# A change to a kernel

A Trainium2 kernel in raw Bass. Each change is traced through the code before it is run; then its result is given, and at the end why.

## The inputs

From the reference program:

~~~python
kernel_name = 'mk_gnn_preln_d1_gnn_r32_a22cc9'
_drawn_inputs = setup_inputs
def setup_inputs(seed: int=0):
    np.random.seed(seed)
    _w = jnp.asarray
    def _rec_inputs():
        import jax
        import jax.numpy as jnp
        _gk = jax.random.key(seed)
        x = -0.000202 + 1 * jax.random.normal(jax.random.fold_in(_gk, 1), (50000, 128), jnp.float32)
        src = jax.random.randint(jax.random.fold_in(_gk, 2), (25000,), 0, 50000, jnp.int32)
        dst = jnp.minimum((50000 * jax.random.uniform(jax.random.fold_in(_gk, 3), (25000,)) ** 2.0).astype(jnp.int32), 49999)
        _o = jnp.argsort(dst, stable=True)
        src = src[_o]
        dst = dst[_o]
        edge_weight = jax.random.uniform(jax.random.fold_in(_gk, 12), (25000,), jnp.float32, 0.0, 0.999998)
        return (x, src, dst, edge_weight)
    x, src, dst, edge_weight = _rec_inputs()
    def _L0_gnn_setup():
        import jax, jax.numpy as jnp
        import numpy as np
        N, E, H = (50000, 25000, 128)
        LN_EPS = 1e-05
        def layer_norm(x, gamma, beta):
            mu = jnp.mean(x, axis=-1, keepdims=True)
            var = jnp.mean((x - mu) ** 2, axis=-1, keepdims=True)
            return (x - mu) * jax.lax.rsqrt(var + LN_EPS) * gamma + beta
        key = jax.random.key(seed)
        ks = jax.random.split(key, 8)
        sc = 1.0 / np.sqrt(2 * H)
        return {'x': jax.random.normal(ks[0], (N, H), dtype=jnp.float32), 'edge_index': jax.random.randint(ks[1], (2, E), 0, N, dtype=jnp.int64), 'edge_weights': jax.random.uniform(ks[2], (E,), dtype=jnp.float32), 'msg_w': jax.random.normal(ks[3], (2 * H, H), dtype=jnp.float32) * sc, 'msg_b': jnp.zeros((H,), jnp.float32), 'msg_g': jnp.ones((H,), jnp.float32), 'msg_beta': jnp.zeros((H,), jnp.float32), 'upd_w': jax.random.normal(ks[4], (2 * H, H), dtype=jnp.float32) * sc, 'upd_b': jnp.zeros((H,), jnp.float32), 'upd_g': jnp.ones((H,), jnp.float32), 'upd_beta': jnp.zeros((H,), jnp.float32), 'gate_w': jax.random.normal(ks[5], (H, 1), dtype=jnp.float32) / np.sqrt(H), 'gate_b': jnp.zeros((1,), jnp.float32)}
    _L0_gnn_all = _L0_gnn_setup()
    _L0_gnn_in = {k: v for k, v in _L0_gnn_all.items() if k in ('msg_w', 'msg_b', 'msg_g', 'msg_beta', 'upd_w', 'upd_b', 'upd_g', 'upd_beta', 'gate_w', 'gate_b')}
    del _L0_gnn_all
    return {'x': x, 'src': src, 'dst': dst, 'edge_weight': edge_weight, 'L0_gnn_msg_w': _L0_gnn_in['msg_w'], 'L0_gnn_msg_b': _L0_gnn_in['msg_b'], 'L0_gnn_msg_g': _L0_gnn_in['msg_g'], 'L0_gnn_msg_beta': _L0_gnn_in['msg_beta'], 'L0_gnn_upd_w': _L0_gnn_in['upd_w'], 'L0_gnn_upd_b': _L0_gnn_in['upd_b'], 'L0_gnn_upd_g': _L0_gnn_in['upd_g'], 'L0_gnn_upd_beta': _L0_gnn_in['upd_beta'], 'L0_gnn_gate_w': _L0_gnn_in['gate_w'], 'L0_gnn_gate_b': _L0_gnn_in['gate_b']}
def setup_inputs(seed=0):
    import zlib
    import numpy as np
    out = dict(_drawn_inputs(seed))
    spreads = {'L0_gnn_msg_b': (0.0, 0.659),
     'L0_gnn_msg_g': (1.0, 0.6),
     'L0_gnn_msg_beta': (0.0, 0.8),
     'L0_gnn_upd_b': (0.0, 0.1),
     'L0_gnn_upd_g': (1.0, 0.2),
     'L0_gnn_upd_beta': (0.0, 0.276)}
    factors = {}
    for name, (base, spread) in spreads.items():
        noise = np.random.default_rng([zlib.crc32(name.encode()), seed]).standard_normal(out[name].shape)
        drawn = base * np.exp(spread * noise) if base else spread * noise
        out[name] = jnp.asarray(drawn.astype(out[name].dtype))
    for name, factor in factors.items():
        out[name] = (out[name] * factor).astype(out[name].dtype)
    return out
~~~

## The kernel

This version passes the check below. Parts that the changes do not touch are left out, as marked.

~~~python
from contextlib import ExitStack
import concourse.bass as bass
from concourse import mybir
N, E, H = 50000, 25000, 128
P = 128
# ... lines 6 to 11 stand in the diff
FULL = E // J
# ... lines 13 to 15 left out
EARLY = 5
# ... lines 17 to 22 stand in the diff
XS = 8
# ... lines 24 to 26 left out
ALU, ACT, AX = mybir.AluOpType, mybir.ActivationFunctionType, mybir.AxisListType
class Group:
    def __init__(self, at, turn=None, un=0, bases=None):
        self.at, self.turn, self.un, self.bases = at, turn, un, bases
    def back(self, k):
        return Group(self.at - k, self.turn, self.un, self.bases)
    def times(self, c, d=0):
        return c * self.at + d if self.turn is None else self.turn * (c * self.un) + (c * self.at + d)
    def rounds(self, c, d=0, ring=4):
        a = c * (self.at // ring) + d
        return a if self.turn is None else self.turn * (c * self.un // ring) + a
class Steps:
    def __init__(self, sem, per):
        self.sem, self.per, self.eng, self.g, self.n = sem, per, None, None, 0
    def begin(self, eng, g):
        self.eng, self.g, self.n = eng, g, 0
# ... lines 43 to 46 left out
    def wait(self):
        self.eng.wait_ge(self.sem, self.g.times(self.per, self.n))
    def after(self, eng, g, n=None):
        eng.wait_ge(self.sem, g.times(self.per, self.per if n is None else n))
def run_steps(eng, step, n_groups, skew, lead, un, first=0, beside=None):
    turns = (n_groups - 1 - lead) // un
    stop = lead + turns * un
    for s in range(first, lead):
        step(Group(s))
    with eng.Fori(0, turns) as i:
        bases = {}
        for u in range(un):
            step(Group(lead + u, i, un, bases))
    for s in range(stop, n_groups + skew):
        step(Group(s))
        if beside is not None and s >= n_groups:
            beside(Group(s - n_groups))
def live(g, n_groups):
    return g.turn is not None or 0 <= g.at < n_groups
def beyond(g, n):
    return g.turn is not None or g.at >= n
def build(nc, x, src, dst, edge_weight, msg_w, msg_b, msg_g, msg_beta, upd_w, upd_b, upd_g, upd_beta,
          gate_w, gate_b, out):
    ctx = ExitStack()
    nc.disable_value_cache = True
    with ctx:
        def sb(name, shape, dt=f32):
            return ctx.enter_context(nc.sbuf_tensor(name, shape, dt))
        def sem(name):
            return ctx.enter_context(nc.semaphore(name))
        def sem4(name):
            return [sem(f"{name}{i}") for i in range(4)]
        sums_dram = nc.dram_tensor("running_sums", (EPAD, H), f32).ap()
        sorted_dram = nc.dram_tensor("sorted_edges", (EPAD, 4), i32).ap()
# ... lines 81 to 128 stand in the diff
        w_f = cont_wb[:, J:2 * J]
# ... lines 130 to 156 left out
        stage_r, stage_e = spare[:, 5 * J:5 * J + 1], spare[:, 5 * J + 4:5 * J + 8]
# ... lines 158 to 164 stand in the diff
        s_memset = sem("edge_pads_set")
        s_const = sem("constants_built")
        s_prep = sem("prep_done_by_vector")
# ... lines 168 to 173 stand in the diff
        s_stage = sem("sort_row_staged")
        s_row = sem("sort_row_written")
        s_back = sem("sorted_edges_loaded")
        s_fall = sem("vector_steps_of_sort")
        s_x = [sem(f"x_loaded{i}") for i in range(XS)]
# ... lines 179 to 184 left out
        def stages(kind, names):
            return {n: Steps(sem(f"{kind}_{n}"), per) for n, per in names.items()}
        common = {
            "stats": 2,
# ... lines 189 to 203 stand in the diff
        tl.update(stages("tail", {"msg": 1, "sum": 1, "aflip": 1, "at": 1}))
        ed = stages("edge", {**common, "stats": 4, "h": 2, "ht": 1,
# ... lines 206 to 213 left out
                             "msg": 1,
# ... lines 215 to 220 stand in the diff
                return rows4(ring[:, a:a + n * H])
# ... lines 222 to 229 left out
        def one_mark(L, eng, g, ins):
            L.begin(eng, g)
            L.mark(ins)
        def row_stats(L, g, rows, at):
            for m in range(rows.shape[1]):
                last = nc.vector.bn_stats(st[:, g.at % 4, at + m, :], rows[:, m, :])
            return last
        def aggregate(L, g, n):
            for m in range(n):
                last = nc.vector.bn_aggr(mv[:, (g.at + 1) % 4, m, :], st[:, g.at % 4, m, :])
# ... lines 240 to 252 left out
        def logs(act, d, s, k, scale=1.0):
            one_mark(d["ln"], act, s, nc.scalar.activation(lnv[:, s.at % 4, 0:k], mv[:, s.at % 4, 0:k, 1], ACT.Ln,
# ... lines 255 to 260 stand in the diff
            d["rstd"].after(dve, g.back(-1))
# ... lines 262 to 264 left out
        def h_rows(g, dest, rows, at):
            s4 = (g.at + 1) % 4
            for m in range(rows.shape[1]):
# ... lines 268 to 283 stand in the diff
                ed["post"].after(act, g)
                L.begin(act, g)
                L.mark(nc.scalar.activation(e1[:, b, :], ge[:, g.at % 2, :], ACT.Ln, bias=1.0))
# ... lines 287 to 300 stand in the diff
                d["post"].after(dve, g)
                L.begin(dve, g)
                L.mark(nc.vector.tensor_scalar(e1[:, b, 0:n], ge[:, g.at % 2, 0:n], 1.0, None, ALU.add))
            elif which == 1:
                L.wait()
                L.mark(nc.vector.reciprocal(gt[:, b, 0:n], e1[:, b, 0:n]))
# ... lines 307 to 312 stand in the diff
        def over_rows(v, n=G):
            return v[:, :].unsqueeze(1).to_broadcast([P, n, H])
        def by_std(t, prod, slot, at, row, n=G, before_last=None):
            for k in range(n):
                if k == n - 1 and before_last is not None:
                    before_last()
# ... lines 319 to 331 stand in the diff
            sp.wait_ge(s_memset, 1)
            for dest, a, landed in ((dst_i, dst, s_dst), (src_i, src, s_e), (w_f, edge_weight, s_e)):
                for lo, hi in ((0, WIDE), (WIDE, FULL)):
                    sp.dma_start(dest[lo:hi, :], a[lo * J:hi * J].rearrange("(p j) -> p j", j=J)).then_inc(landed, 16)
# ... lines 336 to 343 left out
            def node_step(s):
# ... lines 345 to 349 left out
                if live(g, NG):
                    nd["final"].after(sp, g)
                    if g.turn is None and g.at == NG - 1:
                        q = g.back(1)
                        sp.wait_ge(s_st[q.at % 4], q.rounds(16, 16))
                    sp.dma_start(rows(out, g), o[:, g.at % 4]).then_inc(s_st[g.at % 4], 16)
            for g in range(XS):
# ... lines 357 to 362 stand in the diff
                ed["sum"].after(sp, g)
                c = g.times(G)
                v = sums_v[:, c:c + G, :] if g.turn is None else sums_v[:, bass.ds(c, G), :]
                sp.dma_start(v, acc[:, g.at % 4]).then_inc(s_sums[g.at % 4], 16)
            run_steps(sp, edge_step, EG, 0, 9, 4)
            for i in range(4):
                sp.wait_ge(s_st[i], 16 * len(range(i, NG, 4)))
                sp.wait_ge(s_sums[i], 16 * len(range(i, EG, 4)))
                sp.wait_ge(s_scat[i], 16 * G * len(range(i, EG, 4)))
            sp.wait_ge(s_to, 16)
        @block.gpsimd
        def _(pool):
# ... lines 375 to 380 stand in the diff
                                    pattern=[[1, P]], channel_multiplier=-1)
# ... lines 382 to 451 left out
                pool.wait_ge(ed["final"].sem, g + 1)
# ... lines 453 to 461 left out
            pool.wait_ge(tl["final"].sem, 1)
# ... lines 463 to 465 left out
        def _(dve):
            prep_n = [0]
            def link(ins):
                prep_n[0] += 1
                ins.then_inc(s_prep, 1)
                dve.wait_ge(s_prep, prep_n[0])
# ... lines 472 to 478 stand in the diff
            dve.wait_ge(s_const, 2)
            def node_step(s):
                g = s.back(4)
                fin, new = live(g, NG), live(s, NG)
                if fin:
                    gain(dve, nd, g, 0)
                if new:
                    dve.wait_ge(s_x[s.at % XS], s.rounds(16, 16, XS))
                    L = nd["stats"]
# ... lines 488 to 492 left out
                if fin:
# ... lines 494 to 521 stand in the diff
                link(nc.vector.tensor_scalar(dbl, ones[:, :], dst_f[:, J - 1:J], None, ALU.mult))
# ... lines 523 to 592 left out
            dve.wait_ge(s_prep_pe, 4)
# ... lines 594 to 611 stand in the diff
            link(nc.vector.tensor_tensor(bias[0:1, 2, :], bias[0:1, 1, :], bias_b[0:1, 1, :], ALU.subtract))
            nc.vector.tensor_copy(bias_b[0:1, 2, :], bias[0:1, 2, :]).then_inc(s_bsplit, 1)
# ... lines 614 to 648 left out
            def edge_step(s):
                g, m = s.back(7), s.back(4)
                fin, new, summing = live(g, EG), live(s, EG), live(m, EG)
# ... lines 652 to 660 left out
                if new:
                    dve.wait_ge(s_gsrc[s.at % 4], s.rounds(G * 16, G * 16))
                    at = slot_base(dve, s)
                    L = ed["stats"]
# ... lines 665 to 671 stand in the diff
                if live(q, EG):
                    if beyond(q, 4):
# ... lines 674 to 688 stand in the diff
                    L.mark(row_stats(L, s, slot(s, 1, at), G))
# ... lines 690 to 704 left out
                for k in range(G):
# ... lines 706 to 711 left out
                    if fin:
                        last = mix_row(g, k, h_dst[:, (g.at + NG) % XS], slot(g, 1, fat), o[:, g.at % 4])
                    if new and k in (0, 2):
                        L.wait()
                        moment(L, s, 2 * G, k // 2)
                if fin:
                    one_mark(ed["mix"], dve, g, last)
# ... lines 719 to 725 stand in the diff
                L = tl["stats"]
# ... lines 727 to 730 left out
                elif s.at == 2:
                    L.wait()
                    L.mark(nc.vector.bn_aggr(tail_mv[:, 0, :], tail_st[:, :]))
                elif s.at == 4:
# ... lines 735 to 741 stand in the diff
            for k in range(3):
                gain(dve, tl, z, k, 1)
            tl["gain"].after(dve, z)
# ... lines 745 to 773 stand in the diff
                    nd["post"].after(act, s.back(4))
# ... lines 775 to 779 left out
                if live(g, NG):
# ... lines 781 to 794 stand in the diff
                if live(s.back(7), EG):
# ... lines 796 to 800 left out
                if live(g, EG):
                    ed["flip"].after(act, g)
                    nc.scalar.activation(ht_src[:, g.at % 2, :], pt[:, 0, :], ACT.Copy)
                rstds(act, ed, s, 4 * G)
                if live(g, EG):
                    one_mark(ed["ht"], act, g, nc.scalar.activation(ht_dst[:, (g.at + NG) % 4, :], pt[:, 1, :], ACT.Copy))
# ... lines 807 to 815 stand in the diff
                if live(g, EG):
# ... lines 817 to 826 left out
                    gates(act, s.back(6), 1)
# ... lines 828 to 839 stand in the diff
                if s.at == 3:
                    tl["stats"].after(act, z)
                    tail_std(0)
                elif s.at == 5:
# ... lines 844 to 859 stand in the diff
                for k in range(rows.shape[1]):
                    last = nc.tensor.transpose(dest[:, k * H:(k + 1) * H], rows[:, k, :], ident[:, :])
                return last
            def put_bias(dest, lo, hi):
                n = dest.shape[1]
                nc.tensor.matmul(dest, ones3[:, :], bias3[:, lo:hi].unsqueeze(1).to_broadcast([3, n, hi - lo]),
# ... lines 866 to 871 stand in the diff
            pe.wait_ge(s_prep, VIOLATIONS)
            nc.tensor.matmul(pm[0:1, 2, 0:1], col[:, 2:3], ones[:, 0:1], start=True, stop=True).then_inc(s_prep_pe, 1)
            pe.wait_ge(s_prep, BORDERS2)
            spread(pm[:, 0, :], dbf)
            spread(pm[:, 1, :], dbl).then_inc(s_prep_pe, 1)
            pe.wait_ge(s_prep, MATRICES)
# ... lines 878 to 899 stand in the diff
                    one_mark(ed["aflip"], pe, g, flip(pa[:, :], acc[:, g.at % 4]))
                g = s.back(2)
                if live(g, EG):
# ... lines 903 to 908 stand in the diff
                                         start=False, stop=False)
                        last = nc.tensor.matmul(pm[:, k, :], ht_dst[:, (g.at + NG) % 4, k * H:(k + 1) * H], w_all[:, 1, :],
                                                start=False, stop=k == G - 1)
# ... lines 912 to 930 stand in the diff
                    flip(pt[:, 0, :], hrow[:, (g.at + NG) % 4])
# ... lines 932 to 941 stand in the diff
            tl["h"].after(pe, z)
            nc.tensor.transpose(pt[:, 0, 0:H], tail_h, ident[:, :]).then_inc(tl["flip"].sem, 1)
            pe.wait_ge(tl["sum"].sem, 1)
# ... lines 945 to 954 stand in the diff
# ... lines 955 to 967 left out
~~~

## The check

Each version is built for the chip and then run in the instruction-level simulator with its race detector on. The run must end, and the outputs must be finite and agree with the reference within bounds. A version can fail by a data race, a semaphore race, a deadlock, NaN or inf, wrong values, a read of memory that it has not written, or a refusal by the build. The simulator fills memory that was never written with NaN and refuses most reads of bytes that still belong to an earlier tile.

## Change 1, to the kernel above

~~~diff
--- before.py
+++ after.py
@@ -6,6 +6,7 @@
 G = 4
 NG = -(-N // (P * G))
 LAST_BASE = N - P * G
+LAST_IN_PM = max(g for g in range(NG) if g % 4 == 2)
 J = 196
 EG = J // G
 EPAD = P * J
@@ -17,6 +18,7 @@
 AHEAD = 8
 REFILLED = 36
 EPS = 1e-5
+ROOT = float(H) ** 0.5
 FAR = float(1 << 20)
 NO_NODE = 1 << 17
 EUN = 8
@@ -81,48 +83,53 @@
         ring = sb("ring", [P, RING * 2 * G * H])
         work = sb("work", [P, 14 * G * H])
         o = work[:, 0:4 * G * H].rearrange("p (a k h) -> p a k h", a=4, h=H)
-        t_buf = work[:, 4 * G * H:8 * G * H].rearrange("p (a k h) -> p a k h", a=4, h=H)
-        ht_dst = work[:, 8 * G * H:12 * G * H].rearrange("p (a f) -> p a f", a=4)
-        ht_src = work[:, 12 * G * H:14 * G * H].rearrange("p (a f) -> p a f", a=2)
+        t_buf = work[:, 4 * G * H:6 * G * H].rearrange("p (a k h) -> p a k h", a=2, h=H)
+        ht_dst = work[:, 6 * G * H:10 * G * H].rearrange("p (a f) -> p a f", a=4)
+        ht_src = work[:, 10 * G * H:12 * G * H].rearrange("p (a f) -> p a f", a=2)
+        dev_t = work[0:G + 1, 12 * G * H + 2 * H:13 * G * H].rearrange("p (a h) -> p a h", a=2)
+        shifts = work[0:G + 1, 13 * G * H:14 * G * H]
         hrow = sb("hrow", [P, 4, G, H])
         acc = sb("acc", [P, 4, G, H])
         at_ = sb("at", [P, 2, G * H])
         xload = sb("xload", [P, XS, G, H])
-        junk = sb("junk", [P, 2, G, H], bf16)
+        junk = sb("junk", [P, 2, H], bf16)
         w_all = sb("w_all", [P, 4, H])
-        w_u1 = sb("w_u1", [P, H + 1])
+        w_y = sb("w_y", [P, 2, H])
         g_msg = sb("g_msg", [P, H])
         be_msg = sb("be_msg", [P, H])
         g_upd = sb("g_upd", [P, H])
-        be_upd = sb("be_upd", [P, H])
         ident = sb("ident", [P, P])
         ones = hrow[:, 0, 0, :]
         below = hrow[:, 0, 1, :]
         above = hrow[:, 0, 2, :]
-        bias = hrow[0:1, 1:3, :, :].rearrange("p a b h -> p (a b h)")[:, 0:3 * (2 * H + 1)].rearrange(
-            "p (c h) -> p c h", c=3)
-        bias_sum = sb("bias_sum", [1, 2])
-        bias_b = hrow[0:1, 3, :, :].rearrange("p b h -> p (b h)").bitcast(bf16)[:, 0:3 * (2 * H + 1)].rearrange(
-            "p (c h) -> p c h", c=3)
-        bias3 = sb("bias3", [3, 2 * H + 1], bf16)
+        bias = hrow[0:1, 1:3, :, :].rearrange("p a b h -> p (a b h)")[:, 0:6 * H].rearrange("p (c h) -> p c h", c=3)
+        bias_u = hrow[0:1, 3, 3, :]
+        bias_sum = sb("bias_sum", [1, 4])
+        bias_b = hrow[0:1, 3, 0:3, :].rearrange("p b h -> p (b h)").bitcast(bf16).rearrange("p (c h) -> p c h", c=3)
+        bias3 = sb("bias3", [3, 2 * H], bf16)
         ones3 = sb("ones3", [3, P], bf16)
+        wsum = sb("wsum", [P, 4])
         wmean = sb("wmean", [P, 4])
+        wturn = sb("wturn", [P, 2])
         st = sb("st", [P, 4, 2 * G, 6])
         mv = sb("mv", [P, 4, 16, 2])
         lnv = sb("lnv", [P, 4, 16])
         rs = sb("rs", [P, 4, 16])
+        dev = sb("dev", [P, 4, G])
         s_dif = sb("s_dif", [P, 2 * G])
         s_var = sb("s_var", [P, 2 * G])
         tail_mv = sb("tail_mv", [P, 2, 2])
         tail_st = sb("tail_st", [P, 6])
         tail_ln = sb("tail_ln", [P, 2])
         tail_rs = sb("tail_rs", [P, 2])
+        tail_dev = sb("tail_dev", [P, 1])
         tail_nb = sb("tail_nb", [P, 1])
         nb = sb("nb", [P, 4, 2 * G])
         ge = sb("ge", [P, 2, G])
         e1 = sb("e1", [P, 4, G])
         gt = sb("gt", [P, 4, G])
         omg = sb("omg", [P, 4, G])
+        grs = sb("grs", [P, 4, G])
         src_i = sb("src_i", [P, J], i32)
         cont_wb = sb("cont_wb", [P, 2 * J])
         dst_i = cont_wb[:, 0:J].bitcast(i32)
@@ -158,7 +165,9 @@
         pt = ctx.enter_context(nc.psum_tensor("pt", [P, 2, G * H], f32))
         pm = ctx.enter_context(nc.psum_tensor("pm", [P, G, H], f32))
         pa = ctx.enter_context(nc.psum_tensor("pa", [P, G * H], f32))
-        py = ctx.enter_context(nc.psum_tensor("py", [P, 2, G, 2 * H], f32))
+        pu = ctx.enter_context(nc.psum_tensor("pu", [P, 2, G * H], f32))
+        pq = ctx.enter_context(nc.psum_tensor("pq", [P, G, H], f32))
+        pd = ctx.enter_context(nc.psum_tensor("pd", [P, G * H], f32))
         s_w = sem("weights_loaded")
         s_dst = sem("targets_loaded")
         s_e = sem("edges_loaded")
@@ -168,6 +177,7 @@
         s_prep_pe = sem("prep_done_by_tensor")
         s_wready = sem("weights_centred")
         s_b3 = sem("bias_parts_placed")
+        s_zero = sem("shift_rows_zeroed")
         s_bsplit = sem("bias_parts_split")
         s_key = sem("sort_keys_loaded")
         s_rank = sem("edges_ranked")
@@ -189,15 +199,16 @@
             "nb": 1,
             "gain": 3,
             "mix": 1,
-            "gamma": 1, "beta": 1,
+            "grs": 1, "t": 1,
             "ln": 1, "rstd": 1,
             "h": 1,
             "ht": 1,
             "post": 1,
-            "relu": 1,
+            "dev": 1,
             "final": 1,
             "flip": 1,
             "upd": 1,
+            "devt": 1, "shift": 1,
         }
         nd = stages("node", common)
         tl = stages("tail", common)
@@ -215,6 +226,8 @@
                              "aflip": 1})
         def rows4(v):
             return v.rearrange("p (k h) -> p k h", h=H)
+        node_u = [rows4(pu[:, 0, :]), rows4(pu[:, 1, :]), pm[:, :, :], rows4(pa[:, :])]
+        edge_u = node_u[0:2]
         def slot(g, part, base=None, n=G):
             if g.turn is None:
                 a = (g.at % RING) * 2 * G * H + part * G * H
@@ -255,6 +268,7 @@
                                                            bias=eps_col[:, :], scale=scale))
         def rstds(act, d, s, k):
             act.wait_ge(d["ln"].sem, s.times(1, 1))
+            nc.scalar.activation(dev[:, s.at % 4, :], lnv[:, s.at % 4, k - G:k], ACT.Exp, scale=0.5)
             one_mark(d["rstd"], act, s, nc.scalar.activation(rs[:, s.at % 4, 0:k], lnv[:, s.at % 4, 0:k], ACT.Exp,
                                                              scale=-0.5))
         def minus_mean(dve, d, g, n, factor=-1.0):
@@ -268,16 +282,21 @@
                 last = nc.scalar.activation(dest[:, m, :], rows[:, m, :], ACT.Relu, bias=nb[:, s4, at + m:at + m + 1],
                                             scale=rs[:, s4, at + m:at + m + 1])
             return last
-        def squares(prod, slot, at, n=G, j=0, scale=float(H) ** -0.5):
+        def squares(prod, slot, at, n=G, j=0, scale=1.0 / ROOT, width=H):
             for k in range(n):
-                last = nc.scalar.activation(junk[:, j, k, :], prod[:, k, 0:H], ACT.Square, scale=scale,
+                last = nc.scalar.activation(junk[:, j, 0:width], prod[:, k, 0:width], ACT.Square, scale=scale,
                                             accum_out=mv[:, slot, at + k, 1:2])
             return last
-        def post(act, d, g, slot, at, n=G, scale=float(H) ** -0.5):
+        def post(act, d, g, slot, at, n=G, scale=1.0 / ROOT):
             d["upd"].after(act, g)
-            squares(py[:, g.at % 2], slot, at, n, 0, scale)
-            one_mark(d["post"], act, g, nc.scalar.activation(ge[:, g.at % 2, 0:n], py[:, g.at % 2, 0:n, H], ACT.Exp,
+            squares(pq, slot, at, n, 0, scale, H - 1)
+            one_mark(d["post"], act, g, nc.scalar.activation(ge[:, g.at % 2, 0:n], pq[:, 0:n, H - 1], ACT.Exp,
                                                              scale=-1.0))
+        def dev_row(act, d, g, n=G):
+            d["devt"].after(act, g)
+            if beyond(g, 2):
+                d["shift"].after(act, g.back(2))
+            one_mark(d["dev"], act, g, nc.scalar.activation(dev_t[0:n, g.at % 2, :], pd[0:n, 0:H], ACT.Copy))
         def gates(act, g, which):
             L, b = ed["gate"], g.at % 4
             if which == 0:
@@ -287,14 +306,6 @@
             else:
                 L.wait()
                 L.mark(nc.scalar.activation(gt[:, b, :], e1[:, b, :], ACT.Exp, scale=-1.0))
-        def gated_relu(act, d, g, n=G, first=0, done=True):
-            if first == 0:
-                d["beta"].after(act, g)
-            for k in range(first, n):
-                last = nc.scalar.activation(t_buf[:, g.at % 4, k, :], t_buf[:, g.at % 4, k, :], ACT.Relu,
-                                            scale=gt[:, g.at % 4, k:k + 1])
-            if done:
-                one_mark(d["relu"], act, g, last)
         def gain(dve, d, g, which, n=G):
             L, b = d["gain"], g.at % 4
             if which == 0:
@@ -307,6 +318,14 @@
             else:
                 L.wait()
                 L.mark(nc.vector.tensor_scalar(omg[:, b, 0:n], gt[:, b, 0:n], -1.0, 1.0, ALU.mult, ALU.add))
+        def scaled_gate(dve, d, g, slot, at):
+            one_mark(d["grs"], dve, g, nc.vector.tensor_tensor(grs[:, g.at % 4, :], gt[:, g.at % 4, :],
+                                                               rs[:, slot, at:at + G], ALU.mult))
+        def rectified(dve, d, g, u):
+            d["shift"].after(dve, g)
+            d["grs"].after(dve, g)
+            one_mark(d["t"], dve, g, nc.vector.scalar_tensor_tensor(
+                t_buf[:, g.at % 2], u, 0.0, grs[:, g.at % 4, :].unsqueeze(2).to_broadcast([P, G, H]), ALU.max, ALU.mult))
         def mix_row(g, k, h, xr, dest):
             return nc.vector.scalar_tensor_tensor(dest[:, k, :], h[:, k, :], omg[:, g.at % 4, k:k + 1], xr[:, k, :],
                                                   ALU.mult, ALU.add)
@@ -319,13 +338,13 @@
                 last = nc.vector.scalar_tensor_tensor(t[:, k, :], prod[:, k, 0:H], rs[:, slot, at + k:at + k + 1],
                                                       row[:, :], ALU.mult, ALU.mult)
             return last
-        def beta(dve, d, g, t, by, n=G, name="beta", after="gamma"):
-            d[after].after(dve, g)
-            one_mark(d[name], dve, g, nc.vector.tensor_tensor(t, t, over_rows(by, n), ALU.add))
+        def beta_m(dve, g, t):
+            ed["gamma_m"].after(dve, g)
+            one_mark(ed["beta_m"], dve, g, nc.vector.tensor_tensor(t, t, over_rows(be_msg), ALU.add))
         def final(eng, vec, d, g, dest, n=G):
             d["mix"].after(eng, g)
-            d["relu"].after(eng, g)
-            one_mark(d["final"], eng, g, vec.tensor_tensor(dest, dest, t_buf[:, g.at % 4, 0:n, :], ALU.add))
+            d["t"].after(eng, g)
+            one_mark(d["final"], eng, g, vec.tensor_tensor(dest, dest, t_buf[:, g.at % 2, 0:n, :], ALU.add))
         block = ctx.enter_context(nc.Block())
         @block.sync
         def _(sp):
@@ -357,6 +376,8 @@
                 node_step(Group(g))
             sp.wait_ge(s_bsplit, 1)
             sp.dma_start(bias3[:, :], bias_b[0:1, :, :]).then_inc(s_b3, 16)
+            sp.dma_start(shifts[G:G + 1, :].rearrange("p (k h) -> p k h", h=H),
+                         bias_u.unsqueeze(1).to_broadcast([1, G, H])).then_inc(s_b3, 16)
             run_steps(sp, node_step, NG, XS, 9, 8, first=XS)
             sums_v = sums_dram.rearrange("(p j) h -> p j h", j=J)
             def edge_step(g):
@@ -375,6 +396,7 @@
             nc.gpsimd.memset(ones[:, :], 1.0)
             nc.gpsimd.memset(eps_col[:, :], EPS)
             nc.gpsimd.memset(ones3[:, :], 1.0)
+            nc.gpsimd.memset(dev_t[:, :, :], 1.0)
             nc.gpsimd.iota(tidx[:, 2:3], [[0, 1]], base=0, channel_multiplier=J).then_inc(s_const, 1)
             pool.wait_ge(s_const, 1)
             nc.gpsimd.affine_select(out=ident[:, :], in_=ones[:, :], compare_op=ALU.is_equal, fill=0.0, base=0,
@@ -472,7 +494,9 @@
             nc.vector.memset(src_i[:, :], 0)
             nc.vector.memset(dst_i[:, :], NO_NODE)
             nc.vector.memset(w_f[:, :], 0.0).then_inc(s_memset, 1)
+            nc.vector.memset(shifts[:, :], 0.0).then_inc(s_zero, 1)
             nc.vector.memset(cont[:, :], 0.0)
+            nc.vector.memset(w_y[:, 1, H - 1:H], 0.0)
             nc.vector.memset(mv[:, :, :, :], 1.0)
             link(nc.vector.memset(ones_j, 1.0))
             dve.wait_ge(s_dst, 3 * 16)
@@ -494,28 +518,30 @@
                     gain(dve, nd, g, 2)
                 if live(s.back(1), NG):
                     minus_mean(dve, nd, s.back(1), G)
+                if fin:
+                    nd["rstd"].after(dve, s)
+                    scaled_gate(dve, nd, g, s.at % 4, G)
+                f = s.back(5)
+                if live(f, NG):
+                    final(dve, nc.vector, nd, f, o[:, f.at % 4])
                 if new:
                     L.begin(dve, s)
                     L.mark(row_stats(L, s, xload[:, s.at % XS, 2:4], 2))
                 if fin:
                     if beyond(g, 4):
                         dve.wait_ge(s_st[g.at % 4], g.rounds(16))
-                    nd["rstd"].after(dve, s)
-                    one_mark(nd["gamma"], dve, g, by_std(t_buf[:, g.at % 4], py[:, g.at % 2], s.at % 4, G, g_upd, G,
-                                                         L.wait if new else None))
+                    nd["gain"].after(dve, g)
+                    for k in range(G):
+                        if new and k == G - 1:
+                            L.wait()
+                        last = mix_row(g, k, hrow[:, g.at % 4], xload[:, g.at % XS], o[:, g.at % 4])
+                    one_mark(nd["mix"], dve, g, last)
                 elif new:
                     L.wait()
                 if new:
                     aggregate(L, s, G)
                 if fin:
-                    nd["gain"].after(dve, g)
-                    for k in range(G):
-                        last = mix_row(g, k, hrow[:, g.at % 4], xload[:, g.at % XS], o[:, g.at % 4])
-                    one_mark(nd["mix"], dve, g, last)
-                    beta(dve, nd, g, t_buf[:, g.at % 4], be_upd)
-                f = s.back(6)
-                if live(f, NG):
-                    final(dve, nc.vector, nd, f, o[:, f.at % 4])
+                    rectified(dve, nd, g, node_u[g.at % 4])
             def border_columns():
                 link(nc.vector.tensor_copy(dst_f, dst_i[:, :]))
                 nc.vector.tensor_scalar(dbf, ones[:, :], dst_f[:, 0:1], None, ALU.mult)
@@ -594,18 +620,29 @@
             link(nc.vector.tensor_copy(col[:, 12:14], pm[:, 2, 0:2]))
             node_step(Group(0))
             node_step(Group(1))
-            dve.wait_ge(s_w, 10 * 16)
-            nc.vector.reduce_sum(bias_sum[0:1, 0:2], bias[0:1, 0, 0:2 * H].rearrange("p (a h) -> p a h", a=2), AX.X)
-            link(nc.vector.reduce_sum(wmean[:, :], w_all[:, :, :], AX.X))
-            nc.vector.tensor_scalar(bias_sum[0:1, :], bias_sum[0:1, :], 1.0 / H, None, ALU.mult)
-            link(nc.vector.tensor_scalar(wmean[:, :], wmean[:, :], 1.0 / H, None, ALU.mult))
-            for a in range(4):
+            dve.wait_ge(s_w, 13 * 16)
+            nc.vector.reduce_sum(bias_sum[0:1, 0:1], bias[0:1, 0, 0:H], AX.X)
+            nc.vector.reduce_sum(bias_sum[0:1, 1:2], bias_u, AX.X)
+            nc.vector.tensor_scalar(bias_sum[0:1, 2:3], bias_u[:, H - 1:H], 1.0 / (ROOT - 1.0), None, ALU.mult)
+            nc.vector.tensor_scalar(wturn[:, :], w_all[:, 2:4, H - 1], 1.0 / (ROOT - 1.0), None, ALU.mult)
+            link(nc.vector.reduce_sum(wsum[:, :], w_all[:, :, :], AX.X))
+            nc.vector.scalar_tensor_tensor(bias_sum[0:1, 2:3], bias_sum[0:1, 1:2], 1.0 / (ROOT * (ROOT - 1.0)),
+                                           bias_sum[0:1, 2:3], ALU.mult, ALU.subtract)
+            nc.vector.tensor_scalar(bias_sum[0:1, 0:2], bias_sum[0:1, 0:2], 1.0 / H, None, ALU.mult)
+            nc.vector.scalar_tensor_tensor(wturn[:, :], wsum[:, 2:4], 1.0 / (ROOT * (ROOT - 1.0)), wturn[:, :],
+                                           ALU.mult, ALU.subtract)
+            link(nc.vector.tensor_scalar(wmean[:, :], wsum[:, :], 1.0 / H, None, ALU.mult))
+            for a in range(2):
                 nc.vector.tensor_scalar(w_all[:, a, :], w_all[:, a, :], wmean[:, a:a + 1], None, ALU.subtract)
+                nc.vector.tensor_scalar(w_y[:, a, 0:H - 1], w_all[:, 2 + a, 0:H - 1], wturn[:, a:a + 1], None,
+                                        ALU.subtract)
+            nc.vector.tensor_scalar(bias[0:1, 0, 0:H], bias[0:1, 0, 0:H], bias_sum[0:1, 0:1], None, ALU.subtract)
+            link(nc.vector.tensor_scalar(bias[0:1, 0, H:2 * H - 1], bias_u[:, 0:H - 1], bias_sum[0:1, 2:3], None,
+                                         ALU.subtract))
             for a in range(2):
-                last = nc.vector.tensor_scalar(bias[0:1, 0, a * H:(a + 1) * H], bias[0:1, 0, a * H:(a + 1) * H],
-                                               bias_sum[0:1, a:a + 1], None, ALU.subtract)
-            link(last)
-            nc.vector.tensor_copy(w_u1[:, 0:H], w_all[:, 2, :])
+                nc.vector.scalar_tensor_tensor(w_all[:, 2 + a, :], w_all[:, 2 + a, :], wmean[:, 2 + a:3 + a], g_upd[:, :],
+                                               ALU.subtract, ALU.mult)
+            nc.vector.scalar_tensor_tensor(bias_u, bias_u, bias_sum[0:1, 1:2], g_upd[0:1, :], ALU.subtract, ALU.mult)
             link(nc.vector.tensor_copy(bias_b[0:1, 0, :], bias[0:1, 0, :]))
             link(nc.vector.tensor_tensor(bias[0:1, 1, :], bias[0:1, 0, :], bias_b[0:1, 0, :], ALU.subtract))
             link(nc.vector.tensor_copy(bias_b[0:1, 1, :], bias[0:1, 1, :]))
@@ -665,7 +702,10 @@
                     row_stats(L, s, slot(s, 0, at), 0)
                 if live(s.back(1), EG):
                     minus_mean(dve, ed, s.back(1), 2 * G, -0.5)
-                f = s.back(9)
+                if fin:
+                    ed["rstd"].after(dve, s)
+                    scaled_gate(dve, ed, g, s.at % 4, 3 * G)
+                f = s.back(8)
                 if live(f, EG):
                     final(dve, nc.vector, ed, f, o[:, f.at % 4])
                 q = s.back(3)
@@ -674,15 +714,13 @@
                         dve.wait_ge(s_sums[q.at % 4], q.rounds(16))
                     ed["rstd"].after(dve, s)
                     one_mark(ed["gamma_m"], dve, q, by_std(acc[:, q.at % 4], pm, s.at % 4, 2 * G, g_msg))
-                    beta(dve, ed, q, acc[:, q.at % 4], be_msg, G, "beta_m", "gamma_m")
+                    beta_m(dve, q, acc[:, q.at % 4])
                 if fin:
                     if beyond(g, 4):
                         dve.wait_ge(s_scat[g.at % 4], g.rounds(16 * G))
                     else:
                         dve.wait_ge(s_st[g.at], 16 * len(range(g.at, NG, 4)))
-                    ed["rstd"].after(dve, s)
-                    one_mark(ed["gamma"], dve, g, by_std(t_buf[:, g.at % 4], py[:, g.at % 2], s.at % 4, 3 * G, g_upd))
-                    beta(dve, ed, g, t_buf[:, g.at % 4], be_upd)
+                    rectified(dve, ed, g, edge_u[g.at % 2])
                 if new:
                     L.begin(dve, s)
                     dve.wait_ge(s_gdst[s.at % 4], s.rounds(G * 16, G * 16))
@@ -719,7 +757,7 @@
                 if new:
                     L.wait()
                     moment(L, s, 2 * G, 2)
-            run_steps(dve, node_step, NG, 6, 9, 8, first=4, beside=edge_step)
+            run_steps(dve, node_step, NG, 5, 9, 8, first=4, beside=edge_step)
             z = Group(0)
             tx, th = tail_x.unsqueeze(1), tail_h.unsqueeze(1)
             def tail_step(s):
@@ -735,7 +773,7 @@
                     tl["rstd"].after(dve, z)
                     one_mark(tl["nb"], dve, z, nc.vector.scalar_tensor_tensor(
                         tail_nb[:, :], tail_mv[:, 0, 0:1], -1.0, tail_rs[:, 0:1], ALU.mult, ALU.mult))
-            run_steps(dve, edge_step, EG, 9, 2 * EUN, EUN, first=6, beside=tail_step)
+            run_steps(dve, edge_step, EG, 8, 2 * EUN, EUN, first=5, beside=tail_step)
             tl["msg"].after(dve, z)
             dve.wait_ge(s_tf, 16)
             one_mark(tl["sum"], dve, z, nc.vector.tensor_tensor(tail_a, pm[:, 0, :], tail_f, ALU.add))
@@ -745,29 +783,32 @@
             one_mark(tl["mix"], dve, z, mix_row(z, 0, th, tx, tail_o.unsqueeze(1)))
             ed["final"].after(dve, Group(EG - 1))
             dve.wait_ge(tl["rstd"].sem, 2)
-            one_mark(tl["gamma"], dve, z, nc.vector.scalar_tensor_tensor(
-                t_buf[:, 0, 0, :], py[:, 0, 0, 0:H], tail_rs[:, 1:2], g_upd[:, :], ALU.mult, ALU.mult))
-            beta(dve, tl, z, t_buf[:, 0, 0:1], be_upd, 1)
+            one_mark(tl["grs"], dve, z, nc.vector.tensor_tensor(grs[:, 0, 0:1], gt[:, 0, 0:1], tail_rs[:, 1:2], ALU.mult))
+            tl["grs"].after(dve, z)
+            tl["shift"].after(dve, z)
+            one_mark(tl["t"], dve, z, nc.vector.tensor_scalar(t_buf[:, 0, 0, :], pu[:, 0, 0:H], 0.0, grs[:, 0, 0:1],
+                                                              ALU.max, ALU.mult))
             final(dve, nc.vector, tl, z, tail_o.unsqueeze(1), 1)
         @block.scalar
         def _(act):
             act.dma_start(w_all[:, 0:2, :], msg_w.rearrange("(a p) h -> p a h", p=P)).then_inc(s_w, 16)
             act.dma_start(w_all[:, 2:4, :], upd_w.rearrange("(a p) h -> p a h", p=P)).then_inc(s_w, 16)
             act.dma_start(bias[0:1, 0, 0:H], msg_b.rearrange("(a h) -> a h", a=1)).then_inc(s_w, 16)
-            act.dma_start(bias[0:1, 0, H:2 * H], upd_b.rearrange("(a h) -> a h", a=1)).then_inc(s_w, 16)
-            act.dma_start(bias[0:1, 0, 2 * H:2 * H + 1], gate_b.rearrange("(a h) -> a h", a=1)).then_inc(s_w, 16)
-            act.dma_start(w_u1[:, H:H + 1], gate_w).then_inc(s_w, 16)
-            for dest, a in ((g_msg, msg_g), (be_msg, msg_beta), (g_upd, upd_g), (be_upd, upd_beta)):
+            act.dma_start(bias_u, upd_b.rearrange("(a h) -> a h", a=1)).then_inc(s_w, 16)
+            act.dma_start(bias[0:1, 0, 2 * H - 1:2 * H], gate_b.rearrange("(a h) -> a h", a=1)).then_inc(s_w, 16)
+            act.dma_start(w_y[:, 0, H - 1:H], gate_w).then_inc(s_w, 16)
+            for dest, a in ((g_msg, msg_g), (be_msg, msg_beta), (g_upd, upd_g)):
                 act.dma_start(dest[:, :], a.partition_broadcast(P)).then_inc(s_w, 16)
+            act.wait_ge(s_zero, 1)
+            for k in range(G):
+                act.dma_start(shifts[k:k + 1, k * H:(k + 1) * H], upd_beta.rearrange("(a h) -> a h", a=1)
+                              ).then_inc(s_w, 16)
             nc.scalar.preload_act_table_set("natural_log_exp_and_others")
             act.wait_ge(s_prep, BORDERS1)
             def evacuate(d, g, dest, source, func, stage, flip):
                 d[flip].after(act, g)
                 one_mark(d[stage], act, g, nc.scalar.activation(dest, source, func))
             def node_step(s):
-                r = s.back(6)
-                if live(r, NG):
-                    gated_relu(act, nd, r, 1, done=False)
                 if live(s.back(1), NG):
                     nd["stats"].after(act, s.back(1))
                 if live(s.back(4), NG):
@@ -781,14 +822,14 @@
                     evacuate(nd, g, ht_dst[:, g.at % 4, :], pt[:, g.at % 2, :], ACT.Copy, "ht", "flip")
                 if not filling:
                     rstds(act, nd, s, 2 * G)
-                if live(r, NG):
-                    gated_relu(act, nd, r, first=1)
+                if live(s.back(3), NG):
+                    post(act, nd, s.back(3), (s.at + 1) % 4, G)
+                if live(s.back(4), NG):
+                    dev_row(act, nd, s.back(4))
                 g = s.back(1)
                 if live(g, NG):
                     nd["nb"].after(act, g)
                     one_mark(nd["h"], act, g, h_rows(g, hrow[:, g.at % 4], xload[:, g.at % XS], 0))
-                if live(s.back(3), NG):
-                    post(act, nd, s.back(3), (s.at + 1) % 4, G)
             def edge_step(s):
                 if live(s.back(1), EG):
                     ed["stats"].after(act, s.back(1))
@@ -807,9 +848,8 @@
                 g = s.back(5)
                 if live(g, EG):
                     evacuate(ed, g, at_[:, g.at % 2, :], pa[:, :], ACT.Copy, "at", "aflip")
-                if live(s.back(8), EG):
-                    ed["gate"].after(act, s.back(8))
-                    gated_relu(act, ed, s.back(8))
+                if live(s.back(7), EG):
+                    dev_row(act, ed, s.back(7))
                 if live(s.back(6), EG):
                     post(act, ed, s.back(6), (s.at + 1) % 4, 3 * G, G, 1.0)
                 g = s.back(1)
@@ -828,12 +868,14 @@
                 if live(s.back(2), EG):
                     ed["msg"].after(act, s.back(2))
                     one_mark(ed["square_m"], act, s.back(2), squares(pm, (s.at + 1) % 4, 2 * G, G, 1, 1.0))
-            run_steps(act, node_step, NG, 6, 9, 8, beside=edge_step)
+            run_steps(act, node_step, NG, 4, 9, 8, beside=edge_step)
             z = Group(0)
             def tail_std(n):
                 nc.scalar.activation(tail_ln[:, n:n + 1], tail_mv[:, n, 1:2], ACT.Ln, bias=eps_col[:, :]
                                      ).then_inc(tl["ln"].sem, 1)
                 act.wait_ge(tl["ln"].sem, n + 1)
+                if n == 1:
+                    nc.scalar.activation(tail_dev[:, :], tail_ln[:, n:n + 1], ACT.Exp, scale=0.5)
                 nc.scalar.activation(tail_rs[:, n:n + 1], tail_ln[:, n:n + 1], ACT.Exp, scale=-0.5
                                      ).then_inc(tl["rstd"].sem, 1)
             def tail_step(s):
@@ -844,16 +886,16 @@
                     tl["nb"].after(act, z)
                     one_mark(tl["h"], act, z, nc.scalar.activation(tail_h, tail_x, ACT.Relu, bias=tail_nb[:, :],
                                                                    scale=tail_rs[:, 0:1]))
-            run_steps(act, edge_step, EG, 8, 2 * EUN, EUN, first=6, beside=tail_step)
+            run_steps(act, edge_step, EG, 7, 2 * EUN, EUN, first=4, beside=tail_step)
             evacuate(tl, z, ht_dst[:, 0, 0:H], pt[:, 0, 0:H], ACT.Copy, "ht", "flip")
             evacuate(tl, z, at_[:, 1, 0:H], pa[:, 0:H], ACT.Copy, "at", "aflip")
             tl["upd"].after(act, z)
-            nc.scalar.activation(junk[:, 0, 0, :], py[:, 0, 0, 0:H], ACT.Square, scale=float(H) ** -0.5,
+            nc.scalar.activation(junk[:, 0, 0:H - 1], pq[:, 0, 0:H - 1], ACT.Square, scale=1.0 / ROOT,
                                  accum_out=tail_mv[:, 1, 1:2])
-            one_mark(tl["post"], act, z, nc.scalar.activation(ge[:, 0, 0:1], py[:, 0, 0:1, H], ACT.Exp, scale=-1.0))
+            one_mark(tl["post"], act, z, nc.scalar.activation(ge[:, 0, 0:1], pq[:, 0:1, H - 1], ACT.Exp, scale=-1.0))
             tl["post"].after(act, z)
             tail_std(1)
-            gated_relu(act, tl, z, 1)
+            dev_row(act, tl, z, 1)
         @block.tensor
         def _(pe):
             def flip(dest, rows):
@@ -866,6 +908,13 @@
                                  start=True, stop=False)
             def spread(dest, column_spread):
                 return nc.tensor.matmul(dest, column_spread, ident[:, :], start=True, stop=True)
+            def dev_flip(d, s, g, column, n=G):
+                if beyond(g, 1):
+                    d["dev"].after(pe, g.back(1))
+                one_mark(d["devt"], pe, g, nc.tensor.transpose(pd[0:n, 0:H], column, ident[:, :]))
+            def shift(d, g, u, n=G):
+                d["dev"].after(pe, g)
+                one_mark(d["shift"], pe, g, nc.tensor.matmul(u, dev_t[:, g.at % 2, :], rows4(shifts[:, 0:n * H]), start=False, stop=True))
             pe.wait_ge(s_const, 2)
             pe.wait_ge(s_prep, BORDERS1)
             spread(pm[:, 0, :], dbf).then_inc(s_prep_pe, 1)
@@ -878,22 +927,36 @@
             nc.tensor.matmul(pm[:, 2, 0:1], carry_m[:, :], col[:, 9:10], start=True, stop=True)
             nc.tensor.matmul(pm[:, 2, 1:2], m2, col[:, 10:11], start=True, stop=True).then_inc(s_prep_pe, 1)
             def node_step(s):
+                v = s.back(4)
+                if live(v, NG):
+                    nd["rstd"].after(pe, s)
+                    dev_flip(nd, s, v, dev[:, s.at % 4, :])
+                g = s.back(2)
+                if live(g, NG):
+                    nd["ht"].after(pe, g)
+                    if beyond(g, 4):
+                        nd["t"].after(pe, g.back(4))
+                    for k in range(G):
+                        nc.tensor.matmul(node_u[g.at % 4][:, k, :], ht_dst[:, g.at % 4, k * H:(k + 1) * H], w_all[:, 2, :],
+                                         start=True, stop=False)
+                    if beyond(g, 1):
+                        nd["post"].after(pe, g.back(1))
+                    put_bias(pq[:, :, :], H, 2 * H)
+                    for k in range(G):
+                        last = nc.tensor.matmul(pq[:, k, :], ht_dst[:, g.at % 4, k * H:(k + 1) * H], w_y[:, 0, :],
+                                                start=False, stop=k == G - 1)
+                    one_mark(nd["upd"], pe, g, last)
+                if live(v, NG):
+                    shift(nd, v, node_u[v.at % 4])
                 g = s.back(1)
                 if live(g, NG):
                     nd["h"].after(pe, g)
                     one_mark(nd["flip"], pe, g, flip(pt[:, g.at % 2, :], hrow[:, g.at % 4]))
-                g = s.back(2)
-                if live(g, NG):
-                    nd["ht"].after(pe, g)
-                    if beyond(g, 2):
-                        nd["gamma"].after(pe, g.back(2))
-                    for k in range(0, G, 2):
-                        put_bias(py[:, g.at % 2, k:k + 2, 0:H + 1], H, 2 * H + 1)
-                    for k in range(G):
-                        last = nc.tensor.matmul(py[:, g.at % 2, k, 0:H + 1], ht_dst[:, g.at % 4, k * H:(k + 1) * H],
-                                                w_u1[:, :], start=False, stop=k % 2 == 1)
-                    one_mark(nd["upd"], pe, g, last)
             def edge_step(s):
+                v = s.back(7)
+                if live(v, EG):
+                    ed["rstd"].after(pe, s)
+                    dev_flip(ed, s, v, dev[:, s.at % 4, :])
                 g = s.back(5)
                 if live(g, EG):
                     ed["sum"].after(pe, g)
@@ -903,6 +966,8 @@
                     ed["ht"].after(pe, g)
                     if beyond(g, 1):
                         ed["gamma_m"].after(pe, g.back(1))
+                    else:
+                        nd["t"].after(pe, Group(LAST_IN_PM))
                     put_bias(pm[:, :, :], 0, H)
                     for k in range(G):
                         nc.tensor.matmul(pm[:, k, :], ht_src[:, g.at % 2, k * H:(k + 1) * H], w_all[:, 0, :],
@@ -912,19 +977,29 @@
                     one_mark(ed["msg"], pe, g, last)
                 g = s.back(5)
                 if live(g, EG):
+                    ed["at"].after(pe, g)
                     if beyond(g, 2):
-                        ed["gamma"].after(pe, g.back(2))
+                        ed["t"].after(pe, g.back(2))
                     else:
-                        nd["gamma"].after(pe, Group(NG - 1))
-                    ed["at"].after(pe, g)
-                    for k in range(0, G, 2):
-                        put_bias(py[:, g.at % 2, k:k + 2, 0:H + 1], H, 2 * H + 1)
+                        nd["t"].after(pe, Group(NG - 1))
                     for k in range(G):
-                        nc.tensor.matmul(py[:, g.at % 2, k, 0:H], at_[:, g.at % 2, k * H:(k + 1) * H], w_all[:, 3, :],
+                        nc.tensor.matmul(edge_u[g.at % 2][:, k, :], at_[:, g.at % 2, k * H:(k + 1) * H], w_all[:, 3, :],
+                                         start=True, stop=False)
+                        nc.tensor.matmul(edge_u[g.at % 2][:, k, :], ht_dst[:, (g.at + NG) % 4, k * H:(k + 1) * H],
+                                         w_all[:, 2, :], start=False, stop=False)
+                    if beyond(g, 1):
+                        ed["post"].after(pe, g.back(1))
+                    else:
+                        nd["post"].after(pe, Group(NG - 1))
+                    put_bias(pq[:, :, :], H, 2 * H)
+                    for k in range(G):
+                        nc.tensor.matmul(pq[:, k, :], at_[:, g.at % 2, k * H:(k + 1) * H], w_y[:, 1, :],
                                          start=False, stop=False)
-                        last = nc.tensor.matmul(py[:, g.at % 2, k, 0:H + 1], ht_dst[:, (g.at + NG) % 4, k * H:(k + 1) * H],
-                                                w_u1[:, :], start=False, stop=k % 2 == 1)
+                        last = nc.tensor.matmul(pq[:, k, :], ht_dst[:, (g.at + NG) % 4, k * H:(k + 1) * H], w_y[:, 0, :],
+                                                start=False, stop=k == G - 1)
                     one_mark(ed["upd"], pe, g, last)
+                if live(v, EG):
+                    shift(ed, v, edge_u[v.at % 2])
                 g = s.back(1)
                 if live(g, EG):
                     ed["h"].after(pe, g)
@@ -932,10 +1007,10 @@
                     one_mark(ed["flip"], pe, g, flip(pt[:, 1, :], h_dst[:, (g.at + NG) % XS]))
             node_step(Group(0))
             node_step(Group(1))
-            pe.wait_ge(s_b3, 16)
+            pe.wait_ge(s_b3, 2 * 16)
             pe.wait_ge(s_prep, WEIGHTS)
-            run_steps(pe, node_step, NG, 2, 9, 8, first=2, beside=edge_step)
-            run_steps(pe, edge_step, EG, 5, 2 * EUN, EUN, first=2)
+            run_steps(pe, node_step, NG, 4, 9, 8, first=2, beside=edge_step)
+            run_steps(pe, edge_step, EG, 7, 2 * EUN, EUN, first=4)
             z = Group(0)
             nc.tensor.matmul(pm[:, 0, :], carry_m[:, :], acc[:, (EG - 1) % 4, G - 1, :], start=True, stop=True
                              ).then_inc(tl["msg"].sem, 1)
@@ -945,10 +1020,15 @@
             nc.tensor.transpose(pa[:, 0:H], tail_a, ident[:, :]).then_inc(tl["aflip"].sem, 1)
             tl["ht"].after(pe, z)
             tl["at"].after(pe, z)
-            put_bias(py[:, 0, 0:1, 0:H + 1], H, 2 * H + 1)
-            nc.tensor.matmul(py[:, 0, 0, 0:H], at_[:, 1, 0:H], w_all[:, 3, :], start=False, stop=False)
-            nc.tensor.matmul(py[:, 0, 0, 0:H + 1], ht_dst[:, 0, 0:H], w_u1[:, :], start=False, stop=True
+            nc.tensor.matmul(pu[:, 0, 0:H], at_[:, 1, 0:H], w_all[:, 3, :], start=True, stop=False)
+            nc.tensor.matmul(pu[:, 0, 0:H], ht_dst[:, 0, 0:H], w_all[:, 2, :], start=False, stop=False)
+            put_bias(pq[:, 0:1, :], H, 2 * H)
+            nc.tensor.matmul(pq[:, 0, :], at_[:, 1, 0:H], w_y[:, 1, :], start=False, stop=False)
+            nc.tensor.matmul(pq[:, 0, :], ht_dst[:, 0, 0:H], w_y[:, 0, :], start=False, stop=True
                              ).then_inc(tl["upd"].sem, 1)
+            pe.wait_ge(tl["rstd"].sem, 2)
+            dev_flip(tl, z, z, tail_dev[:, :], 1)
+            shift(tl, z, pu[:, 0, 0:H].unsqueeze(1), 1)
 INPUTS = ["x", "src", "dst", "edge_weight"] + ["L0_gnn_" + n for n in (
     "msg_w", "msg_b", "msg_g", "msg_beta", "upd_w", "upd_b", "upd_g", "upd_beta", "gate_w", "gate_b")]
 def kernel(**inputs):
~~~

### Trace

1. The hunks, in order.
- `LAST_IN_PM`, `ROOT`: constants.
- Buffers: `t_buf` 4 slots to 2; `ht_dst`/`ht_src` move; `dev_t`, `shifts` enter `work`; `junk` shrinks; `w_u1`, `be_upd` go; `w_y`, `bias_u`, `wsum`, `wturn`, `dev`, `tail_dev`, `grs` come.
- PSUM: `py` becomes `pu`, `pq`, `pd`.
- Semaphores: `s_zero`; stages `grs`, `t`, `dev`, `devt`, `shift` replace `gamma`, `beta`, `relu`.
- Helpers: `node_u`/`edge_u`; `rstds` also writes `dev`; `squares`/`post` read 127 columns of `pq`; `dev_row`, `scaled_gate`, `rectified`, `beta_m`.
- Sync: second `s_b3` DMA. Pool: memset of `dev_t`. Vector: memsets, node order, weight preparation, edge order, skews, tail. Scalar: 13 loads, `dev_row` calls, skews. Tensor: `dev_flip`, `shift`, new node and edge products, tail.

2. PSUM space. `py` held 2·4·256·4 = 8192 bytes per partition, four banks. `pu` takes two banks, `pq` one, `pd` one. With `pt` (two), `pm` and `pa`, the total is eight banks, which fits. SBUF: `junk` falls from 2048 to 512 bytes and `be_upd`, `w_u1` go, against about 1 KiB for `w_y` and small additions.

3. Overlays in `work`. With G·H = 512, `t_buf` is 2048:3072, `ht_dst` 3072:5120, `ht_src` 5120:6144, `dev_t` 6400:6656, `shifts` 6656:7168. These are disjoint. `bias_b` uses `hrow` rows 0 to 2 of slot 3: 384 fp32 words, 768 bf16 values, exactly 3·256; `bias_u` is row 3. Aliases of `work` in unprinted lines cannot be checked.

4. Preparation. Is the load count right? Two weight loads, three bias loads, `gate_w`, three broadcasts and four `upd_beta` rows make 13, matching `dve.wait_ge(s_w, 13 * 16)`. The `upd_beta` loads follow `act.wait_ge(s_zero, 1)`, so the zero memset of `shifts` comes first. The number of `link` calls in the rewritten preparation up to the bias splits is unchanged (sum, mean, bias, first split), so `WEIGHTS` keeps its place. `s_b3` now receives 32, and the wait is `2 * 16`. `wturn` = S/(√H(√H−1)) − last/(√H−1) is the reflection that carries the mean direction onto the last column, so the 127 squares sum to the centred square sum. The last column carries the gate: `gate_w` in `w_y[:, 0]`, zero in `w_y[:, 1]`. This closes.

5. `dev_t`: row 4 is 1.0 by the Pool memset, and rows 0 to 3 are written by `dev_row`. `shifts` row 4 is `bias_u` and row k holds `upd_beta` in its own block. The product is bias plus std·beta. Operands are legal: K = 5 from partition 0, output 512 fp32, one bank.

6. Skews. NG = 98, EG = 49. Vector node steps run to 102, and `f = s.back(5)` reaches 97. Scalar and Tensor node steps run to 101, and `s.back(4)` reaches 97. Edge handoff begins at 5, 4 and 4, matching the number of `beside` calls. Edge skews 8, 7, 7 drain `f`, `dev_row` and `v`.

7. Node order on Tensor, middle step s = 20. `dev_flip` for v = 16 waits `rstd` of 20. The update of g = 18 waits `nd["t"]` of 14, made by Vector at its step 18, where `g = s.back(4)` = 14. Slot 18%4 = 2 was last group 14's, so the ring of four is right. It waits `post` of 17, which Scalar issues in step 20 after `rstds`, and that needs `upd` of 17 from Tensor step 19. Then `shift` of 16 waits `dev` of 16, which needs `devt`, already issued. No cycle.

8. Is the accumulation in a node slot sound? Each of four matmuls into one bank has `start=True, stop=False`. The Trainium skill's PSUM page states that a first matmul clears the written bits of the whole 2 KiB bank over its quadrants. After k = 3, only columns 384:512 have bits set. The later `shift` has `start=False` over all 512 columns, so it overwrites columns 0:384 with std·beta plus bias and loses the product there. On a chip the values are finite but wrong. The edge code opens its bank the same way four times.

9. Edge order on Tensor, where there are only two slots: `edge_u = node_u[0:2]`. Take s = 7. `v = s.back(7)` is group 0: `dev_flip(ed, s, v, ...)` is issued after `rstd` of 7. Then `aflip` for group 2 and the message product for group 5. Then `g = s.back(5)` is group 2, and the lines are `if beyond(g, 2):` / `ed["t"].after(pe, g.back(2))`. `beyond(Group(2), 2)` is 2 >= 2, true. Tensor therefore waits for `ed["t"]` to reach 1, group 0's mark. The line `shift(ed, v, edge_u[v.at % 2])`, with v = 0, comes only after this block.

10. Who raises `ed["t"]` to 1? Only `rectified` marks it. In Vector's `edge_step`, `g, m = s.back(7), s.back(4)`, so at s = 7 `rectified(dve, ed, g, ...)` handles group 0. Its first line is `d["shift"].after(dve, g)`: wait for `ed["shift"]` >= 1. Only `shift()` on Tensor marks that stage, and for group 0 it is in step 7, behind the wait of step 9. `nd` and `tl` have separate semaphores.

11. Could another earlier trip supply either mark? At s = 5 and 6, Tensor's update groups are 0 and 1, `beyond` is false, and the wait is on `nd["t"]` of 97, which Vector met in its node steps. `v` is −2 and −1, not live, so no `shift` occurred. Edge `t` and edge `shift` are both 0 when step 7 begins. The lead is 16, so step 7 is straight code and no register arithmetic intervenes. The two waits hold each other on every schedule.

12. Is the wait itself needed? Group 2 writes `pu` slot 0, which still holds group 0's sum before its shift, so the wait guards a real reuse. The node ring of four has distance s−6 against fin at s−4; the edge ring of two has distance s−7 against fin at s−7.

13. Remaining places. `LAST_IN_PM` is 94, and `pm` is guarded by `nd["t"]` of 94, met by Vector at step 98. `dev_t` at edge groups 0 and 1 follows node `shift` through in-order Tensor work and `devt`. `squares` now rewrites one `junk` row; the Trainium skill gives ScalarE a strict FIFO, and nothing reads `junk`. For `scaled_gate` at the edges, `ed["rstd"].after(dve, s)` follows the gates of step s−1 on Scalar's queue.

14. Ranking. The circular wait at edge step 7, between Tensor's wait on `ed["t"]` and Vector's wait on `ed["shift"]`, is certain and stops the run before outputs can be compared. The cleared written bits come second. The forecast is a hang.

Verdict before the run: it deadlocks (chance of passing: 2 in 100).

### Result

The version failed with a data race.

~~~text
RaceCondition: Single-core race (core 0)
WRITE(bias_sum) without proper synchronization with prior op READ(bias_sum) which is DVE instruction #55, but this WRITE is only synchronized with DVE instructions through #54.
Prior Instruction I-1518 : DVE TensorScalarPtr wait:S[prep_done_by_vector]>=17 out=[dt.float32@bias_sum_set+2:[[4, 1], [1, 1]]] in=[dt.float32@bias_sum_set+1:[[4, 1], [1, 1]], 0.008569986989356836, dt.float32@bias_sum_set+2:[[4, 1], [1, 1]]] op0=AluOpType.mult reverse0=False op1=AluOpType.subtract reverse1=False apply_transpose=False is_tensor_scalar_addr=False is_scalar_tensor_tensor=True is_tensor_tensor_scan=False negate_second_output=False 
Current Instruction I-1519 : DVE TensorScalarPtr out=[dt.float32@bias_sum_set:[[4, 1], [1, 2]]] in=[dt.float32@bias_sum_set:[[4, 1], [1, 2]], 0.0078125] op0=AluOpType.mult reverse0=False op1=AluOpType.bypass reverse1=False apply_transpose=False is_tensor_scalar_addr=False is_scalar_tensor_tensor=False is_tensor_tensor_scan=False negate_second_output=False 
~~~

## Trying a fix

The message sets DVE #55 (I-1518), which reads `bias_sum` column 1, against I-1519, which scales columns 0 and 1 in place. It is synchronized only through #54, and no `link` lies between. The change's unscaled sum read brought this. A repair can give the scaled mean another home: free column 3 keeps every `link` count, while another `link` would shift them. `squares` has likely the same slip: four unsynchronized writes share one `junk` row. G rows serve both callers, since Scalar waits on its own marks between them. Behind that, steps 9 to 11 hold: edge `shift` must precede the update that waits for `ed["t"]`. As for step 8's cleared bits, only k = 0 may clear the bank's written bits, in both update loops.

~~~diff
--- before.py
+++ after.py
@@ -93,5 +93,5 @@
         at_ = sb("at", [P, 2, G * H])
         xload = sb("xload", [P, XS, G, H])
-        junk = sb("junk", [P, 2, H], bf16)
+        junk = sb("junk", [P, G, H], bf16)
         w_all = sb("w_all", [P, 4, H])
         w_y = sb("w_y", [P, 2, H])
@@ -285,5 +285,5 @@
         def squares(prod, slot, at, n=G, j=0, scale=1.0 / ROOT, width=H):
             for k in range(n):
-                last = nc.scalar.activation(junk[:, j, 0:width], prod[:, k, 0:width], ACT.Square, scale=scale,
+                last = nc.scalar.activation(junk[:, k, 0:width], prod[:, k, 0:width], ACT.Square, scale=scale,
                                             accum_out=mv[:, slot, at + k, 1:2])
             return last
@@ -629,5 +629,6 @@
             nc.vector.scalar_tensor_tensor(bias_sum[0:1, 2:3], bias_sum[0:1, 1:2], 1.0 / (ROOT * (ROOT - 1.0)),
                                            bias_sum[0:1, 2:3], ALU.mult, ALU.subtract)
-            nc.vector.tensor_scalar(bias_sum[0:1, 0:2], bias_sum[0:1, 0:2], 1.0 / H, None, ALU.mult)
+            nc.vector.tensor_scalar(bias_sum[0:1, 0:1], bias_sum[0:1, 0:1], 1.0 / H, None, ALU.mult)
+            nc.vector.tensor_scalar(bias_sum[0:1, 3:4], bias_sum[0:1, 1:2], 1.0 / H, None, ALU.mult)
             nc.vector.scalar_tensor_tensor(wturn[:, :], wsum[:, 2:4], 1.0 / (ROOT * (ROOT - 1.0)), wturn[:, :],
                                            ALU.mult, ALU.subtract)
@@ -643,5 +644,5 @@
                 nc.vector.scalar_tensor_tensor(w_all[:, 2 + a, :], w_all[:, 2 + a, :], wmean[:, 2 + a:3 + a], g_upd[:, :],
                                                ALU.subtract, ALU.mult)
-            nc.vector.scalar_tensor_tensor(bias_u, bias_u, bias_sum[0:1, 1:2], g_upd[0:1, :], ALU.subtract, ALU.mult)
+            nc.vector.scalar_tensor_tensor(bias_u, bias_u, bias_sum[0:1, 3:4], g_upd[0:1, :], ALU.subtract, ALU.mult)
             link(nc.vector.tensor_copy(bias_b[0:1, 0, :], bias[0:1, 0, :]))
             link(nc.vector.tensor_tensor(bias[0:1, 1, :], bias[0:1, 0, :], bias_b[0:1, 0, :], ALU.subtract))
@@ -939,5 +940,5 @@
                     for k in range(G):
                         nc.tensor.matmul(node_u[g.at % 4][:, k, :], ht_dst[:, g.at % 4, k * H:(k + 1) * H], w_all[:, 2, :],
-                                         start=True, stop=False)
+                                         start=k == 0, stop=False)
                     if beyond(g, 1):
                         nd["post"].after(pe, g.back(1))
@@ -976,4 +977,6 @@
                                                 start=False, stop=k == G - 1)
                     one_mark(ed["msg"], pe, g, last)
+                if live(v, EG):
+                    shift(ed, v, edge_u[v.at % 2])
                 g = s.back(5)
                 if live(g, EG):
@@ -985,5 +988,5 @@
                     for k in range(G):
                         nc.tensor.matmul(edge_u[g.at % 2][:, k, :], at_[:, g.at % 2, k * H:(k + 1) * H], w_all[:, 3, :],
-                                         start=True, stop=False)
+                                         start=k == 0, stop=False)
                         nc.tensor.matmul(edge_u[g.at % 2][:, k, :], ht_dst[:, (g.at + NG) % 4, k * H:(k + 1) * H],
                                          w_all[:, 2, :], start=False, stop=False)
@@ -999,6 +1002,4 @@
                                                 start=False, stop=k == G - 1)
                     one_mark(ed["upd"], pe, g, last)
-                if live(v, EG):
-                    shift(ed, v, edge_u[v.at % 2])
                 g = s.back(1)
                 if live(g, EG):
~~~

Column 3 is written once and read after two links, so the reported pair is gone. At edge step 7 `dev` of group 0 needs only work already issued, so `shift`, `t` and then group 2's update can follow. The shift now adds to all 512 columns. `junk` takes 1024 bytes, less than the 2048 before the change. The main risks are left-out aliases of `work` and another unsynchronized pair at the handover from node to edge steps. Chance of passing: 62 in 100.

The patched version passed the check.

The pass confirms the cure of the reported pair; the patched version was not run on a chip. No run tested the `junk`, `shift` and `start=k == 0` hunks alone, so they are not proven one by one. That one `junk` set serves both callers rests partly on left-out Scalar lines. Given up are a third of the `junk` saving (512 of 1536 bytes per partition) and the edge update's issue ahead of the `dev` wait. The argument `j` of `squares` is now unused.

## Why change 1 failed

The rule comes from the message: a Vector write after a Vector read of the same bytes needs a completed wait or an explicit drain between them; queue order does not count. Before the change, a `link` on the reductions stood before the scaling.

Whether a chip is harmed is unclear. The Trainium skill's VectorE page measures a stale read after a write without a wait. It also describes a pipeline drain between Vector instructions, adding that an instruction not held starts earlier; neither point settles this write after a read.

The trace in hindsight. Step 4 went wrong. It counted the `link` calls and checked the reflection algebra, then ended "This closes" without comparing the operands of neighbouring instructions between two links.

Step 13 closed `junk` by the strict FIFO, which is issue order. Whether its repeated rows are a second race, here a write after a write, was not run: the patched version had already given each k its own row.

Steps 9 to 11 hold on recount, but no run showed the deadlock: the race comes earlier, in the preparation. The cleared written bits of step 8 also hold, and no run showed their effect. Step 14 ranked by certainty and skipped the earlier preparation instructions, so its forecast of a hang was wrong for this run.

To carry over. When a change adds or reorders Vector instructions on shared bytes, compare each write with the earlier reads and writes, and each read with the earlier writes, that no wait has yet covered, element by element. Check the preparation code this way before ranking faults in later loops.
